# A change to a kernel

A Trainium2 kernel in raw Bass. Each change is traced through the code before it is run; then its result is given, and at the end why.

## The inputs

The reference program's inputs, by name, type and shape:

~~~text
x: float32 [64, 3, 96, 96]
cls_tok: float32 [1, 1, 192]
L0_tok_W: float32 [192, 768]
L0_tok_b: float32 [192]
L0_attn_W_Q: float32 [12, 192, 64]
L0_attn_b_Q: float32 [12, 64]
L0_attn_W_K: float32 [12, 192, 64]
L0_attn_b_K: float32 [12, 64]
L0_attn_W_V: float32 [12, 192, 64]
L0_attn_b_V: float32 [12, 64]
L0_attn_W_O: float32 [12, 64, 192]
L0_attn_b_O: float32 [192]
L0_ffn_gate_w: float32 [192, 8]
L0_ffn_gate_b: float32 [8]
L0_ffn_w1: float32 [8, 192, 768]
L0_ffn_b1: float32 [8, 768]
L0_ffn_w2: float32 [8, 768, 192]
L0_ffn_b2: float32 [8, 192]
~~~

## The kernel

This version passes the check below. Parts that the changes do not touch are left out, as marked.

~~~python
import concourse.bass as bass
from concourse import mybir
from contextlib import ExitStack
def vit_tower_kernel(nc, x, cls_tok, tok_w, tok_b, w_q, b_q, w_k, b_k, w_v, b_v, w_o, b_o,
                     gate_w, gate_b, w1, b1, w2, b2, out):
    fp32, bf16 = mybir.dt.float32, mybir.dt.bfloat16
    fp32r = mybir.dt.float32r
    i32, u32 = mybir.dt.int32, mybir.dt.uint32
    ALU = mybir.AluOpType
    ACT = mybir.ActivationFunctionType
    AX = mybir.AxisListType
    P = 128
    NI, C, IMG, _ = x.shape
    D, F_IN = tok_w.shape
    KER = 16
    STEP = IMG // KER
    T = STEP * STEP + 1
    H, _, DH = w_q.shape
    HD = H * DH
    E, _, F = w1.shape
    D1 = D - P
# ... lines 22 to 26 left out
    TT = G3 * T
    NT = -(-NI // G3)
    NIT = NT // 2
    NTOK = NI * T
    NPAD = NT * TT
    LAST = NTOK - (NT - 1) * TT
    HC = H // 2
    HB = 4
    NG = H // HB
    KH = F // P
    W2T = 2 * TT
    ROW = D + 2
    REGION = NTOK + P
# ... lines 40 to 44 left out
    assert NTILE % U == 0 and NT % 2 == 0 and ROWS_A * NI == P
# ... lines 46 to 50 left out
    queue = nc.dram_tensor("queue", [(E + 1) * REGION, ROW], fp32).ap()
    ctx = ExitStack()
    with ctx:
# ... lines 54 to 57 left out
        bank = [ctx.enter_context(nc.psum_tensor(f"bank{i}", [P, 512], fp32)) for i in range(8)]
        ident = sb("ident", [P, P])
# ... lines 60 to 65 left out
        idtab = sb("idtab", [P, NT])
# ... lines 67 to 72 left out
        assert 4 * NPAD <= 2 * E * F
        wo = sb("wo", [P, HC, D])
        gw0, gw1 = sb("gw0", [P, E]), sb("gw1", [D1 + 1, E])
# ... lines 76 to 83 left out
        w1bl = w1s[:, :].bitcast(fp32r)[0:D1 + 2, E * F:2 * E * F]
        assert XE + KF * D + 2 * D <= 2 * E * F
        WHI, WLO, WHH, WL1 = range(4)
        with nc.sbuf_tensor("wp", [P, 4, 3 * HD], fp32r) as wp:
            pass
        w2s = sb("w2s", [P, E, KH, D])
        assert 4 * 3 * HD <= E * KH * D
        b2s = sb("b2s", [P, E, D])
        slot0 = sb("slot0", [P, E])
        xq = [sb(f"xq{u}", [P, ROW]) for u in range(U)]
# ... lines 94 to 102 left out
        with ExitStack() as ca:
# ... lines 104 to 107 left out
            wraw0, wraw1 = sba("wraw0", [P, F_IN]), sba("wraw1", [D1, F_IN])
# ... lines 109 to 148 left out
            def _(sp):
# ... lines 150 to 165 left out
                for n, w in enumerate((w_q, w_k, w_v)):
# ... lines 167 to 169 left out
                    for r in range(2):
                        sp.dma_start(wraw[r * D1:(r + 1) * D1, 1, cols].rearrange("c (h e) -> c h e", h=H),
# ... lines 172 to 174 left out
                sp.dma_start(gw1[0:D1, :], gate_w[P:D, :]).then_inc(ld_small, 16)
                sp.dma_start(gw1[D1:D1 + 1, :], gate_b.rearrange("(a e) -> a e", a=1)).then_inc(ld_small, 16)
# ... lines 177 to 182 left out
                for g in range(GROUPS):
# ... lines 184 to 189 left out
                    if g == 1:
# ... lines 191 to 195 left out
                        sp.dma_start(wraw[D1:D1 + 2, 1, :], bqkv_split[:, :]).then_inc(bhl_in, 16)
# ... lines 197 to 203 left out
            def _(act):
# ... lines 205 to 207 left out
                for s in range(TILES_A + 3):
# ... lines 209 to 213 left out
                    if s == 2:
                        act.wait_ge(cls_full, 1)
                        act.wait_ge(const_pool, 5)
                        for part, rows, off in ((XHI, P, 0), (XH1, D1, P), (XHL, D1, P)):
                            last = nc.scalar.copy(xp[0:rows, part, 0:NTOK].rearrange("c (b t) -> c b t", t=T)[:, :, 0],
                                                  bank[7][0:rows, off:off + NI])
                        last.then_inc(xt_out, 1)
# ... lines 221 to 226 left out
                    if n >= 0:
                        g, pj = divmod(n, STEP)
                        act.wait_ge(lt_done, n + 1)
                        for part, rows, off in ((XHI, P, 0), (XH1, D1, P), (XHL, D1, P)):
                            last = nc.scalar.copy(columns(n, part, 0, rows),
                                                  bank[6 + n % 2][0:rows, off:off + P].rearrange("c (r b) -> c r b", r=ROWS_A))
                        last.then_inc(xt_out, 1)
                act.wait_ge(bhl_in, 16)
                nc.scalar.copy(wp[D1:D1 + 2, WL1, :], wraw[D1:D1 + 2, 1, :])
                act.wait_ge(w_acc0, 16)
            @block.gpsimd
            def _(pool):
                pool.memset(ident[:, :], 0.0).then_inc(pool_link, 1)
                pool.wait_ge(pool_link, 1)
                pool.affine_select(out=ident[:, :], in_=ident[:, :], compare_op=ALU.not_equal, fill=1.0,
# ... lines 242 to 245 left out
                pool.memset(xparts[0:D1, XH1, NTOK:NPAD], 0.0).then_inc(const_pool, 1)
                pool.wait_ge(const_pool, 4)
                pool.memset(xparts[D1:P, XH1, :], 1.0).then_inc(const_pool, 1)
# ... lines 249 to 284 left out
            def _(dve):
# ... lines 286 to 304 left out
                def low_tokens(n):
# ... lines 306 to 309 left out
                    nc.vector.tensor_tensor(columns(n, XHL, D1, P), src[0:D1, P:2 * P].rearrange("c (r b) -> c r b", r=ROWS_A),
                                            columns(n, XH1, 0, D1).bitcast(fp32), ALU.subtract).then_inc(xt_low, 1)
                for s in range(TILES_A + 4):
                    if s == 3:
# ... lines 314 to 316 left out
                        nc.vector.tensor_tensor(cls[D1:P, XHL, :], bank[7][0:D1, P:P + NI],
                                                cls[0:D1, XH1, :].bitcast(fp32), ALU.subtract).then_inc(xt_low, 1)
# ... lines 319 to 323 left out
                    if 0 <= m < 6:
                        dve.wait_ge(whi_done, m + 1)
                        cols = slice(m % 3 * HD, (m % 3 + 1) * HD)
                        rows = (P, D1)[m // 3]
                        nc.vector.tensor_tensor(wp[0:rows, (WLO, WL1)[m // 3], cols], wraw[0:rows, m // 3, cols],
                                                wp[0:rows, (WHI, WHH)[m // 3], cols].bitcast(fp32), ALU.subtract)
                    if s == 1:
# ... lines 331 to 337 left out
                        nc.vector.tensor_copy(identb[:, :], ident[0:TT, 0:TT])
                        nc.vector.tensor_copy(idtab[:, :], idtabi[:, :])
                        link(nc.vector.tensor_copy(iota8[:, :], iotai[:, :]))
                        nc.vector.tensor_scalar(slot0[:, :], iota8[:, :], float(REGION), None, ALU.mult).then_inc(const_dve, 1)
# ... lines 342 to 369 left out
            def _(pe):
                pe.wait_ge(const_pool, 1)
                pe.wait_ge(ld_tokw, 32)
                for k in range(KF):
                    nc.tensor.transpose(bank[k][:, 0:P], wraw0[:, k * P:(k + 1) * P], ident[:, :])
                    nc.tensor.transpose(bank[k][:, P:D], wraw1[:, k * P:(k + 1) * P], ident[0:D1, 0:D1]).then_inc(wt_full, 1)
                pe.wait_ge(wt_out, KF)
                for s in range(TILES_A + 3):
                    if s < TILES_A:
# ... lines 379 to 382 left out
                        for k in range(KF):
                            last = nc.tensor.transpose(bank[2 * (s % 2) + k // 4][:, (k % 4) * P:(k % 4 + 1) * P],
                                                       xc[s % 2][:, k * P:(k + 1) * P], ident[:, :])
                        last.then_inc(tr_done, 1)
                    if s == 2:
                        pe.wait_ge(cls_xn, 1)
                        nc.tensor.transpose(bank[7][:, 0:NI], clsn[:, 0:P], ident[0:NI, 0:NI])
                        nc.tensor.transpose(bank[7][0:D1, P:P + NI], clsn[:, P:D], ident[0:NI, 0:NI]).then_inc(cls_full, 1)
                    n = s - 1
                    if 0 <= n < TILES_A:
# ... lines 393 to 396 left out
                        for k in range(KF):
                            last = nc.tensor.matmul(bank[4 + n % 2][:, 0:D], pxt[n % 2][:, k, :], wtok[:, k, :],
                                                    start=(k == 0), stop=(k == KF - 1))
                        last.then_inc(emb_done, 1)
                    n = s - 3
                    if n >= 0:
# ... lines 403 to 405 left out
                        nc.tensor.transpose(bank[6 + n % 2][:, 0:P], xn[n % 2][:, 0:P], ident[:, :])
                        nc.tensor.transpose(bank[6 + n % 2][0:D1, P:2 * P], xn[n % 2][:, P:D], ident[:, :]).then_inc(lt_done, 1)
        PROJ_JOBS, ROT_JOBS, TAIL_JOBS = 5, 6, 6
        with ExitStack() as cb:
            def sbb(name, shape, dt=fp32):
                return cb.enter_context(nc.sbuf_tensor(name, shape, dt))
            def semb(name):
                return cb.enter_context(nc.semaphore(name))
# ... lines 414 to 419 left out
            rinv = [sbb(f"rinv{j}", [TT, H]) for j in range(2)]
            zt = [sbb(f"zt{j}", [P, HC, TT]) for j in range(2)]
            hb = [sbb(f"hb{j}", [TT, D]) for j in range(2)]
            h2 = [sbb(f"h2{j}", [TT, D]) for j in range(2)]
            stb = [sbb(f"stb{j}", [TT, 6]) for j in range(2)]
# ... lines 425 to 431 stand in the diff
            mx8 = [sbb(f"mx8{j}", [TT, 8]) for j in range(2)]
            ix8 = [sbb(f"ix8{j}", [TT, 8], u32) for j in range(2)]
            ixf = [sbb(f"ixf{j}", [TT, 2]) for j in range(2)]
            msk = [sbb(f"msk{j}", [TT, 2, E]) for j in range(2)]
            mskb = [sbb(f"mskb{j}", [TT, E], bf16) for j in range(2)]
            dl = [sbb(f"dl{j}", [TT, 1]) for j in range(2)]
# ... lines 438 to 444 stand in the diff
            padid = sbb("padid", [P, 1], i32)
            cntf, cnti = sbb("cntf", [1, E]), sbb("cnti", [1, E], i32)
            tilef = sbb("tilef", [1, E])
            cum = [tilef] + [sbb(f"cum{n}", [1, E]) for n in range(1, 4)]
            first = sbb("first", [1, E])
# ... lines 450 to 454 left out
            rowf = sbb("rowf", [1, NTILE])
            full = [semb(f"full{b}") for b in range(8)]
            free = [semb(f"free{b}") for b in range(8)]
            xs_ready, row1_done, p_done = semb("xs_ready"), semb("row1_done"), semb("p_done")
            even_done, scored, sub_done, exp_done = semb("even_done"), semb("scored"), semb("sub_done"), semb("exp_done")
            h2_done, mvb_done, rsb_done, xnb_done = semb("h2_done"), semb("mvb_done"), semb("rsb_done"), semb("xnb_done")
# ... lines 461 to 467 stand in the diff
            att_link, tail_link, pool_linkb = semb("att_link"), semb("tail_link"), semb("pool_link_b")
            ld_b1, b1_ready, b1_w, b1_in = semb("ld_b1"), semb("b1_ready"), semb("b1_w"), semb("b1_in")
# ... lines 470 to 475 stand in the diff
            def head_of(g, n):
                return 2 * n + g if g < 2 else 2 * HB + n
            def turn(i, jobs, k):
                return i * jobs + k
            block = cb.enter_context(nc.Block())
            @block.sync
            def _(sp):
                def load_hb(i, j, rows=TT):
                    sp.wait_ge(h2_done, i * 2 + (j + 1))
                    sp.dma_start(hb[j][0:rows, :], resid_rows[bass.ds(i * W2T + j * TT, rows), :]).then_inc(hb_in[j], 16)
                def store_h2(i, j, rows=TT):
                    sp.wait_ge(h2_done, i * 2 + (j + 3))
                    sp.dma_start(acc[bass.ds(i * W2T + j * TT, rows), :], h2[j][0:rows, :]).then_inc(acc_w[j], 16)
                for j in range(2):
                    sp.sem_inc(acc_w[j], 1)
# ... lines 491 to 494 left out
                sp.dma_start(w1b[0:D1, :, :], w1[:, P:D, :].rearrange("e c f -> c e f")).then_inc(ld_w1, 16)
                sp.dma_start(w1b[D1:P, :, :], w1[:, P:D, :].rearrange("e c f -> c e f")).then_inc(ld_w1, 16)
# ... lines 497 to 499 left out
                with sp.Fori(0, NIT - 2) as i:
# ... lines 501 to 503 left out
                store_h2(NIT - 2, 0)
                load_hb(NIT - 1, 0)
                store_h2(NIT - 2, 1)
                load_hb(NIT - 1, 1, LAST)
                sp.wait_ge(b1_w, 32)
                sp.wait_ge(hib_done, E)
                sp.dma_start(w1b[D1:D1 + 2, :, :].rearrange("a e f -> a (e f)"), b1_split[:, :]).then_inc(b1_in, 16)
                store_h2(NIT - 1, 0)
                store_h2(NIT - 1, 1, LAST)
                sp.wait_ge(pads, 1)
                sp.dma_start(queue[E * REGION:E * REGION + P, :], padrow[:, :]).then_inc(pad_w, 16)
                sp.wait_ge(tables, 1)
                for e in range(E // 2):
                    row = sp.value_load(padtab[0:1, e:e + 1], min_val=e * REGION, max_val=e * REGION + NTOK)
                    sp.dma_start(queue[bass.ds(row, P), :], padrow[:, :]).then_inc(pad_w, 16)
                sp.wait_ge(pad_w, 16 * (E // 2 + 1))
                sp.wait_ge(pad_w2, 16 * (E // 2))
                sp.wait_ge(tables, 2)
                for j in range(2):
                    sp.wait_ge(scat[j], 32 * NIT)
                row = sp.value_load(rowtab[0:1, 0:1], min_val=0, max_val=E * REGION)
                sp.dma_start(xq[0][:, :], queue[bass.ds(row, P), :]).then_inc(xq_in[0], 16)
                sp.wait_ge(b1_in, 16)
                for j in range(2):
                    sp.wait_ge(acc_w[j], 16 * NIT + 1)
            @block.gpsimd
            def _(pool):
                def copy_tokens(i):
                    nc.gpsimd.tensor_copy(xs[:, :, :], xp[:, :, bass.ds(i * W2T, W2T)]).then_inc(xs_ready, 1)
                def rstd(i, j):
                    pool.wait_ge(mvb_done, i * 2 + (j + 1))
                    settle(pool)
                    nc.gpsimd.tensor_scalar(veb[j][:, :], mvb[j][:, 1:2], EPS, None, ALU.add).then_inc(pool_linkb, 1)
                    pool.wait_ge(pool_linkb, i * 2 + (j + 1))
                    nc.gpsimd.tensor_tensor(rsb[j][:, :], veb[j][:, :], mhalf[0:TT, :], ALU.pow).then_inc(rsb_done, 1)
                def next_tokens(i):
# ... lines 540 to 604 stand in the diff
                    act.wait_ge(full[b], turn(i, jobs, k))
                    nc.scalar.copy(dst, src).then_inc(free[b], 1)
                def qk_out(i, n):
                    drain(i, n % 2, PROJ_JOBS, n // 2 + 1, qk[:, n, :, :].rearrange("p a t -> p (a t)"),
                          bank[n % 2][:, 0:2 * W2T])
# ... lines 610 to 620 left out
                def x2_out(i, k, j):
                    act.wait_ge(full[7], turn(i, TAIL_JOBS, k))
                    nc.scalar.copy(x2t0[j][:, :], bank[7][:, 0:TT])
                    nc.scalar.copy(x2t1[j][0:D1, :], bank[7][0:D1, TT:2 * TT]).then_inc(free[7], 1)
                def gate_exp(i, j):
                    act.wait_ge(dl_done, i * 2 + (j + 1))
                    nc.scalar.activation(el[j][:, 0:1], dl[j][:, :], ACT.Exp).then_inc(el_done, 1)
# ... lines 628 to 631 left out
                def body(i, tail=True, fill=qk_out, then=lambda n: None):
                    if tail:
                        x2_out(i - 1, 1, 0)
                    probs(i, 0)
                    v_out(i, 0)
                    v_out(i, 1)
                    then(0)
                    pt_out(i, 5, 1, 0)
                    pt_out(i, 6, 1, 1)
                    fill(i + 1, 0)
                    pt_out(i, 5, 2, 2)
                    probs(i, 1)
                    zt_out(i, 6, 2, 0, 0, 4)
                    zt_out(i, 5, 3, 0, 4, 2)
                    if tail:
                        gate_exp(i - 1, 0)
                    fill(i + 1, 1)
                    fill(i + 1, 2)
                    if tail:
                        x2_out(i - 1, 3, 1)
                    fill(i + 1, 3)
                    fill(i + 1, 4)
                    pt_out(i, 6, 3, 0)
                    pt_out(i, 5, 4, 1)
                    if tail:
                        gate_exp(i - 1, 1)
                    fill(i + 1, 5)
                    pt_out(i, 6, 4, 2)
                    then(1)
                    zt_out(i, 6, 5, 1, 0, 4)
                    zt_out(i, 5, 6, 1, 4, 2)
                    then(2)
                for b in range(2):
                    act.sem_inc(free[b], 1)
                for n in range(HC):
                    qk_out(0, n)
                body(0, tail=False)
                with act.Fori(1, NIT - 1) as i:
                    body(i)
# ... lines 671 to 681 left out
                body(NIT - 1, fill=lambda i, n: high_b(n), then=then)
                x2_out(NIT - 1, 1, 0)
                high_a(5)
                high_a(6)
                x2_out(NIT - 1, 3, 1)
                gate_exp(NIT - 1, 0)
                high_a(7)
                gate_exp(NIT - 1, 1)
                act.wait_ge(pads, 1)
                act.wait_ge(tables, 1)
                for e in range(E // 2, E):
                    row = act.value_load(padtab[0:1, e:e + 1], min_val=e * REGION, max_val=e * REGION + NTOK)
                    act.dma_start(queue[bass.ds(row, P), :], padrow[:, :]).then_inc(pad_w2, 16)
                act.wait_ge(pad_w2, 16 * (E // 2))
            @block.vector
            def _(dve):
                ATT_LINKS, TAIL_LINKS = 6, 16
                count = {"att": 0, "tail": 0}
# ... lines 700 to 703 left out
                def link_tail(i, ins):
                    count["tail"] += 1
                    ins.then_inc(tail_link, 1)
                    dve.wait_ge(tail_link, i * TAIL_LINKS + count["tail"])
                def sub_max(i, j):
                    dve.wait_ge(scored, i * 2 + (j + 1))
                    for g in range(NG):
                        sv = bank[2 + g][0:TT, 0:HB * TT].rearrange("q (h k) -> q h k", h=HB)
                        last = nc.vector.reduce_max(mx[j][:, g * HB:(g + 1) * HB], sv, AX.X)
                    link_att(i, last)
                    for g in range(NG):
                        sv = bank[2 + g][0:TT, 0:HB * TT].rearrange("q (h k) -> q h k", h=HB)
                        mb = mx[j][:, g * HB:(g + 1) * HB].rearrange("q (h o) -> q h o", o=1).to_broadcast([TT, HB, TT])
                        last = nc.vector.tensor_tensor(pr[j][:, g * HB:(g + 1) * HB, :], sv, mb, ALU.subtract)
                    last.then_inc(sub_done, 1)
                def norm_probs(i, j):
                    dve.wait_ge(exp_done, i * 2 + (j + 1))
                    link_att(i, nc.vector.reduce_sum(rinv[j][:, :], pr[j][:, :, :], AX.X))
                    link_att(i, nc.vector.reciprocal(rinv[j][:, :], rinv[j][:, :]))
# ... lines 723 to 725 left out
                def o_out(i, b, k, j):
                    dve.wait_ge(full[b], turn(i, ROT_JOBS, k))
                    dve.wait_ge(hb_in[j], (i + 1) * 16)
                    dve.wait_ge(acc_w[j], i * 16 + 1)
                    nc.vector.tensor_tensor(h2[j][:, :], bank[b][0:TT, 0:D], hb[j][:, :], ALU.add).then_inc(free[b], 1)
                    dve.wait_ge(free[b], turn(i, ROT_JOBS, k + 1))
                    nc.vector.bn_stats(stb[j][:, :], h2[j][:, :]).then_inc(h2_done, 1)
# ... lines 733 to 743 stand in the diff
                    nc.vector.tensor_copy(lg[j][:, :], bank[7][0:TT, 0:E]).then_inc(free[7], 1)
                    dve.wait_ge(free[7], turn(i, TAIL_JOBS, k + 1))
                    settle(dve)
                    link_tail(i, nc.vector.max(mx8[j][:, :], lg[j][:, :]))
                    nc.vector.tensor_tensor(dl[j][:, :], mx8[j][:, 1:2], mx8[j][:, 0:1], ALU.subtract).then_inc(dl_done, 1)
                    link_tail(i, nc.vector.max_index(ix8[j][:, :], mx8[j][:, :], lg[j][:, :]))
                    link_tail(i, nc.vector.tensor_copy(ixf[j][:, :], ix8[j][:, 0:2]))
                    for n in range(2):
# ... lines 752 to 758 stand in the diff
                    for n in range(2):
                        last = nc.vector.tensor_tensor_reduce(out=s8[j][:, 1 + n, :], in0=msk[j][:, n, :], in1=s8[j][:, 0, :],
                                                              scale=1.0, scalar=0.0, op0=ALU.mult, op1=ALU.add,
# ... lines 762 to 773 stand in the diff
                    w = w1bl[0:D1, e * F:(e + 1) * F]
                    nc.vector.tensor_tensor(w, w1b[0:D1, e, :], w1bh[0:D1, e * F:(e + 1) * F].bitcast(fp32), ALU.subtract)
                def low_a(e):
                    dve.wait_ge(hia_done, e + 1)
                    w = w1al[:, e * F:(e + 1) * F]
                    nc.vector.tensor_tensor(w, w1a[:, e, :], w1ah[:, e * F:(e + 1) * F].bitcast(fp32), ALU.subtract)
                def low_parts(n0, n1):
                    for n in range(n0, n1):
                        if n < E:
# ... lines 783 to 792 stand in the diff
                    norm_probs(i, 0)
# ... lines 794 to 811 stand in the diff
                    assert count["att"] == ATT_LINKS
                def link(ins):
                    count["tables"] += 1
                    ins.then_inc(link_b, 1)
                    dve.wait_ge(link_b, count["tables"])
                def tables_out():
# ... lines 818 to 834 left out
                    link(nc.vector.scalar_tensor_tensor(rowf[:, :], et[:, :], float(REGION), rowf[:, :], ALU.mult, ALU.add))
# ... lines 836 to 838 left out
                for j in range(2):
                    nc.vector.memset(x2t1[j][D1:D1 + 1, :], 1.0).then_inc(row1_done, 1)
                count["tables"] = 0
                dve.sem_inc(sub_done, 1)
                dve.sem_inc(h2_done, 2)
                for b in (5, 6, 7):
                    dve.sem_inc(free[b], 1)
                dve.wait_ge(ld_b1, 16)
                link(nc.vector.tensor_copy(b1hl[:, 0, :].bitcast(fp32r), b1r[:, :]))
                nc.vector.tensor_tensor(b1hl[:, 1, :].bitcast(fp32r), b1r[:, :], b1hl[:, 0, :], ALU.subtract).then_inc(b1_ready, 1)
# ... lines 849 to 873 stand in the diff
            def _(pe):
                mm = nc.tensor.matmul
                def start(i, b, jobs, k):
                    pe.wait_ge(free[b], turn(i, jobs, k))
                def mm_parts(o, w, x, x_stationary):
                    steps = ((WHI, XHI, P), (WLO, XHI, P), (WHI, XLO, P), (WHH, XHL, P), (WL1, XH1, D1 + 2))
                    for n, (wn, xn_, rows) in enumerate(steps):
                        pair = (w(wn, rows), x(xn_, rows))
                        last = mm(o, *(pair[::-1] if x_stationary else pair), start=(n == 0), stop=(n == len(steps) - 1))
                    return last
                def qk_proj(i, c):
                    b, k = c % 2, c // 2 + 1
                    start(i, b, PROJ_JOBS, k)
                    for n in range(2):
                        o = bank[b][:, n * W2T:(n + 1) * W2T]
                        cols = slice(n * HD + c * P, n * HD + (c + 1) * P)
                        last = mm_parts(o, lambda part, rows: wp[0:rows, part, cols],
                                        lambda part, rows: xp[0:rows, part, bass.ds(i * W2T, W2T)], False)
                    last.then_inc(full[b], 1)
                def v_proj(i, j):
                    for b in range(2):
# ... lines 895 to 897 left out
                        mm_parts(o, lambda part, rows: wp[0:rows, part, cols],
                                 lambda part, rows: xs[0:rows, part, j * TT:(j + 1) * TT], True).then_inc(full[b], 1)
                def scores(i, j):
# ... lines 901 to 903 left out
                    def head(g, n):
                        h = head_of(g, n)
                        rows = slice(DH * (h % 2), DH * (h % 2 + 1))
                        q = qk[rows, h // 2, 0, j * TT:(j + 1) * TT]
                        k = qk[rows, h // 2, 1, j * TT:(j + 1) * TT]
# ... lines 909 to 917 left out
                    for n in range(HB):
                        last = head(1, n)
                    last.then_inc(scored, 1)
                def pt_job(i, b, k, j, g):
                    pe.wait_ge(p_done, i * 2 + (j + 1))
                    start(i, b, ROT_JOBS, k)
                    for n in range(HB):
                        last = nc.tensor.transpose(bank[b][0:TT, n * TT:(n + 1) * TT], pr[j][:, g * HB + n, :], ident[0:TT, 0:TT])
                    last.then_inc(full[b], 1)
                def pv_job(i, b, k, j, chunks, pt_turns):
# ... lines 928 to 930 left out
                    for m, c in enumerate(chunks):
                        for half in range(2):
                            h = 2 * c + half
                            g, n = (half, c) if h < 2 * HB else (2, h - 2 * HB)
                            last = mm(bank[b][DH * half:DH * (half + 1), m * TT:(m + 1) * TT], vs[j][:, h, :], pt[g][:, n, :],
                                      start=True, stop=True)
                    last.then_inc(full[b], 1)
                def o_job(i, b, k, j, zt_turns):
                    for zb, zk in zt_turns:
                        pe.wait_ge(free[zb], turn(i, ROT_JOBS, zk + 1))
                    start(i, b, ROT_JOBS, k)
# ... lines 942 to 952 stand in the diff
                    mm(bank[7][0:TT, 0:E], x2t1[j][:, :], gw1[:, :], start=False, stop=True).then_inc(full[7], 1)
                def rank_job(i, k, j, rows=TT):
                    pe.wait_ge(mask_done, i * 2 + (j + 1))
# ... lines 956 to 967 stand in the diff
                    if tail:
                        gate_job(i - 1, 2, 0)
                    scores(i, 1)
                    v_proj(i, 1)
                    pt_job(i, 5, 1, 0, 0)
                    pt_job(i, 6, 1, 0, 1)
                    if more:
                        qk_proj(i + 1, 0)
                    pt_job(i, 5, 2, 0, 2)
                    pe.wait_ge(free[0], turn(i, PROJ_JOBS, 5))
                    pe.wait_ge(free[1], turn(i, PROJ_JOBS, 5))
                    pv_job(i, 6, 2, 0, range(4), [(5, 1), (6, 1)])
                    pv_job(i, 5, 3, 0, range(4, HC), [(5, 2)])
                    if more:
# ... lines 982 to 988 stand in the diff
                        gate_job(i - 1, 4, 1)
                    if more:
                        qk_proj(i + 1, 4)
                    pt_job(i, 6, 3, 1, 0)
                    pt_job(i, 5, 4, 1, 1)
                    if tail:
                        rank_job(i - 1, 5, 0)
                    if more:
# ... lines 997 to 999 left out
                    if tail:
                        rank_job(i - 1, 6, 1)
                    pe.wait_ge(free[0], turn(i, PROJ_JOBS, 6))
                    pe.wait_ge(free[1], turn(i, PROJ_JOBS, 6))
                    pv_job(i, 6, 5, 1, range(4), [(6, 3), (5, 4)])
                    pv_job(i, 5, 6, 1, range(4, HC), [(6, 4)])
                pe.wait_ge(ld_small, 16 * 4)
# ... lines 1007 to 1021 stand in the diff
        with ExitStack() as cc:
            def sbc(name, shape, dt=fp32):
                return cc.enter_context(nc.sbuf_tensor(name, shape, dt))
            def semc(name):
                return cc.enter_context(nc.semaphore(name))
            idx = [sbc(f"idx{u}", [P, 1], u32) for u in range(U)]
# ... lines 1028 to 1030 left out
            xh1 = [sbc(f"xh1{u}", [D1 + 2, P], fp32r) for u in range(2)]
# ... lines 1032 to 1046 left out
            def _(sp):
                def load_rows(t, u):
                    row = sp.value_load(rowtab[0:1, bass.ds(t, 1)], min_val=0, max_val=E * REGION)
                    sp.dma_start(xq[u][:, :], queue[bass.ds(row, P), :]).then_inc(xq_in[u], 16)
                for u in range(1, U):
                    load_rows(u, u)
                with sp.Fori(0, NLOOP - 1) as i:
# ... lines 1054 to 1058 left out
            def _(pool):
                pool.sem_inc(added, U)
                with pool.Fori(0, NLOOP) as i:
                    for u in range(U):
                        pool.wait_ge(y_scaled, i * U + (u + 3))
                        pool.sem_inc(settled, 1)
                        nc.gpsimd.indirect_dma_start(
                            out=acc[:, :], out_offset=bass.IndirectOffsetOnAxis(idx[u][:, :], 0),
                            in_=yout[u][:, :], in_offset=None, bounds_check=NTOK + P - 1, oob_is_err=True,
                            compute_op=ALU.add).then_inc(sent[u], 16)
                        pool.wait_ge(sent[u], i * 16 + 16)
                        pool.sem_inc(added, 1)
            @block.scalar
            def _(act):
                def step(i, u):
                    t = i * U + u
                    act.wait_ge(h_full, t + 1)
                    for n in range(2):
                        last = nc.scalar.activation(hid[:, n * F // 2:(n + 1) * F // 2],
                                                    bank[1 + 2 * (u % 2) + n][:, 0:F // 2], ACT.Gelu)
                    last.then_inc(gelu_done, 1)
# ... lines 1080 to 1089 left out
                act.sem_inc(gelu_done, 1)
                act.sem_inc(y_scaled, 2)
                step(0, 0)
                def body(i, more=True):
                    for u in range(U):
                        rest(i, u)
                        if u < U - 1:
                            step(i, u + 1)
                        elif more:
                            step(i + 1, 0)
                        scale(i, u)
                with act.Fori(0, NLOOP - 1) as i:
                    body(i)
                body(NLOOP - 1, more=False)
            @block.vector
            def _(dve):
                LINKS = 2
                def rows_in(i, u):
# ... lines 1108 to 1111 left out
                    nc.vector.tensor_copy(xh1[v][0:D1, :], bank[0][0:D1, P:2 * P]).then_inc(link_c, 1)
                    nc.vector.tensor_copy(xhl[v][0:D1, :], bank[0][0:D1, P:2 * P]).then_inc(link_c, 1)
                    dve.wait_ge(link_c, t * LINKS + 2)
                    nc.vector.tensor_tensor(xl0[v][:, :], bank[0][:, 0:P], xh0[v][:, :].bitcast(fp32), ALU.subtract)
                    nc.vector.tensor_tensor(xhl[v][D1:P, :], bank[0][0:D1, P:2 * P], xh1[v][0:D1, :].bitcast(fp32),
# ... lines 1117 to 1124 left out
                def add_bias(i, u):
                    t = i * U + u
                    e = dve.value_load(exptab[0:1, bass.ds(t, 1)], min_val=0, max_val=E - 1)
                    dve.wait_ge(y_full, t + 1)
                    dve.wait_ge(y_scaled, t + 1)
                    nc.vector.tensor_tensor(ysum[u % 2][:, :], bank[7][:, 0:D],
                                            b2s[:, :, :].rearrange("p e d -> p (e d)")[:, bass.ds(e * D, D)],
                                            ALU.add).then_inc(y_added, 1)
                for v in range(2):
                    nc.vector.memset(xh1[v][D1:D1 + 2, :].bitcast(fp32), 1.0)
                dve.sem_inc(y_added, 1)
                dve.sem_inc(xt_ready, 1)
                rows_in(0, 0)
                rows_in(0, 1)
                def body(i, more=True):
                    for u in range(U):
                        rest(i, u)
                        if u < U - 2:
                            rows_in(i, u + 2)
                        elif more:
                            rows_in(i + 1, u + 2 - U)
                        add_bias(i, u)
                with dve.Fori(0, NLOOP - 1) as i:
                    body(i)
                body(NLOOP - 1, more=False)
            @block.tensor
            def _(pe):
                mm = nc.tensor.matmul
                w2_f = w2s[:, :, :, :].rearrange("p e k d -> p (e k d)")
                def transpose_rows(i, u):
# ... lines 1155 to 1157 left out
                    nc.tensor.transpose(bank[0][:, 0:P], xq[u][:, 0:P], ident[:, :])
                    nc.tensor.transpose(bank[0][0:D1, P:2 * P], xq[u][:, P:D], ident[:, :]).then_inc(xt_full, 1)
                def up(i, u, e):
# ... lines 1161 to 1163 left out
                    for n in range(2):
                        o = bank[1 + 2 * (u % 2) + n][:, 0:F // 2]
                        cols = bass.ds(e * F + n * F // 2, F // 2)
# ... lines 1167 to 1170 left out
                        last = mm(o, xh1[v][:, :], w1bl[:, cols], start=False, stop=True)
                    last.then_inc(h_full, 1)
                def transpose_hidden(i, u):
                    t = i * U + u
                    pe.wait_ge(gelu_done, t + 2)
                    for k in range(KH):
                        last = nc.tensor.transpose(bank[5 + k // 4][:, (k % 4) * P:(k % 4 + 1) * P],
                                                   hid[:, k * P:(k + 1) * P], ident[:, :])
                        if k in (3, KH - 1):
                            last.then_inc(ht_full, 1)
                def down(i, u, e):
# ... lines 1182 to 1185 left out
                    for k in range(KH):
                        last = mm(bank[7][:, 0:D], hidt[:, k, :], w2_f[:, bass.ds(e * (KH * D) + k * D, D)],
                                  start=(k == 0), stop=(k == KH - 1))
                    last.then_inc(y_full, 1)
                def expert(t):
                    return pe.value_load(exptab[0:1, bass.ds(t, 1)], min_val=0, max_val=E - 1)
                def body(i, more=True):
                    for u in range(U):
                        transpose_hidden(i, u)
                        if u < U - 2:
                            transpose_rows(i, u + 2)
                        elif more:
                            transpose_rows(i + 1, u + 2 - U)
                        if u < U - 1:
                            up(i, u + 1, expert(i * U + u + 1))
                        elif more:
                            up(i + 1, 0, expert((i + 1) * U))
                        down(i, u, expert(i * U + u))
# ... lines 1204 to 1207 left out
                with pe.Fori(0, NLOOP - 1) as i:
                    body(i)
                body(NLOOP - 1, more=False)
# ... lines 1211 to 1229 left out
~~~

## The check

Each version is built for the chip and then run in the instruction-level simulator with its race detector on. The run must end, and the outputs must be finite and agree with the reference within bounds. A version can fail by a data race, a semaphore race, a deadlock, NaN or inf, wrong values, a read of memory that it has not written, or a refusal by the build. The simulator fills memory that was never written with NaN and refuses most reads of bytes that still belong to an earlier tile.

## Change 1, to the kernel above

~~~diff
--- before.py
+++ after.py
@@ -425,7 +425,7 @@
             mvb = [sbb(f"mvb{j}", [TT, 2]) for j in range(2)]
             veb = [sbb(f"veb{j}", [TT, 1]) for j in range(2)]
             rsb = [sbb(f"rsb{j}", [TT, 1]) for j in range(2)]
-            xr = [[sbb(f"xr{j}{k}", [TT, ROW]) for k in range(2)] for j in range(2)]
+            xr = [[[sbb(f"xr{p}{j}{k}", [TT, ROW]) for k in range(2)] for j in range(2)] for p in range(2)]
             x2t0 = [sbb(f"x2t0{j}", [P, TT]) for j in range(2)]
             x2t1 = [sbb(f"x2t1{j}", [D1 + 1, TT]) for j in range(2)]
             lg = [sbb(f"lg{j}", [TT, E]) for j in range(2)]
@@ -438,7 +438,7 @@
             el = [sbb(f"el{j}", [TT, 2]) for j in range(2)]
             s8 = [sbb(f"s8{j}", [TT, 3, E]) for j in range(2)]
             slf = [sbb(f"slf{j}", [TT, 2]) for j in range(2)]
-            sli = [sbb(f"sli{j}", [TT, 2], u32) for j in range(2)]
+            sli = [[sbb(f"sli{p}{j}", [TT, 2], u32) for j in range(2)] for p in range(2)]
             b1r = sbb("b1r", [P, E * F // P])
             b1hl = sbb("b1hl", [P, 2, E * F // P])
             padrow = sbb("padrow", [P, ROW])
@@ -461,7 +461,6 @@
             mask_done, dl_done, el_done = semb("mask_done"), semb("dl_done"), semb("el_done")
             slot_done, row_done = semb("slot_done"), semb("row_done")
             scat = [semb(f"scat{j}") for j in range(2)]
-            xr_free = [semb(f"xr_free{j}") for j in range(2)]
             settled = {e.engine: semb(f"settled{n}") for n, e in enumerate((nc.vector, nc.gpsimd))}
             hb_in = [semb(f"hb_in{j}") for j in range(2)]
             acc_w = [semb(f"acc_w{j}") for j in range(2)]
@@ -470,6 +469,8 @@
             iotas, pads, pad_w, link_b = semb("iotas"), semb("pads"), semb("pad_w"), semb("link_b")
             pad_w2 = semb("pad_w2")
             hia_done, hib_done = semb("hia_done"), semb("hib_done")
+            NPAIR = (NIT - 3) // 2
+            assert NIT % 2 == 1
             def settle(engine):
                 engine.sem_inc(settled[engine.engine], 1)
             POOL_LOW = 3
@@ -540,65 +541,60 @@
                     pool.wait_ge(full[1], turn(i, PROJ_JOBS, PROJ_JOBS))
                     settle(pool)
                     copy_tokens(i + 1)
-                def row_copies(i, j):
+                def row_copies(i, j, p):
                     pool.wait_ge(xnb_done, i * 2 + (j + 1))
                     settle(pool)
-                    nc.gpsimd.tensor_copy(xr[j][1][:, 0:D], xr[j][0][:, 0:D])
+                    nc.gpsimd.tensor_copy(xr[p][j][1][:, 0:D], xr[p][j][0][:, 0:D])
                     for k in range(2):
-                        last = nc.gpsimd.tensor_copy(xr[j][k][:, D + 1:D + 2], idtab[0:TT, bass.ds(i * 2 + j, 1)])
+                        last = nc.gpsimd.tensor_copy(xr[p][j][k][:, D + 1:D + 2], idtab[0:TT, bass.ds(i * 2 + j, 1)])
                     last.then_inc(row_done, 1)
-                def send_rows(i, j, rows=TT):
+                def send_rows(i, j, p, rows=TT):
                     pool.wait_ge(row_done, i * 2 + (j + 1))
                     pool.wait_ge(slot_done, i * 2 + (j + 1))
                     settle(pool)
                     for k in range(2):
                         nc.gpsimd.indirect_dma_start(
-                            out=queue[:, :], out_offset=bass.IndirectOffsetOnAxis(sli[j][0:rows, k:k + 1], 0),
-                            in_=xr[j][k][0:rows, :], in_offset=None,
+                            out=queue[:, :], out_offset=bass.IndirectOffsetOnAxis(sli[p][j][0:rows, k:k + 1], 0),
+                            in_=xr[p][j][k][0:rows, :], in_offset=None,
                             bounds_check=(E + 1) * REGION - 1, oob_is_err=True).then_inc(scat[j], 16)
                 def low_a(e):
                     pool.wait_ge(hia_done, e + 1)
                     w = w1al[:, e * F:(e + 1) * F]
                     nc.gpsimd.tensor_tensor(w, w1a[:, e, :], w1ah[:, e * F:(e + 1) * F].bitcast(fp32), ALU.subtract)
-                def rows_left(i, j):
-                    pool.wait_ge(scat[j], i * 32 + 32)
-                    pool.sem_inc(xr_free[j], 1)
-                def body(i, tail=True, more=True):
-                    if tail:
-                        row_copies(i - 1, 0)
+                def body(i, p, tail=True, more=True):
+                    if tail:
+                        row_copies(i - 1, 0, 1 - p)
                         rstd(i - 1, 1)
                     if more:
                         next_tokens(i)
                     if tail:
-                        row_copies(i - 1, 1)
-                        send_rows(i - 1, 0)
+                        row_copies(i - 1, 1, 1 - p)
+                        send_rows(i - 1, 0, 1 - p)
                     rstd(i, 0)
                     if tail:
-                        rows_left(i - 1, 0)
-                        send_rows(i - 1, 1)
-                        rows_left(i - 1, 1)
+                        send_rows(i - 1, 1, 1 - p)
                 copy_tokens(0)
-                for j in range(2):
-                    pool.sem_inc(xr_free[j], 1)
                 pool.iota(tii[:, :], pattern=[[1, NTILE]], base=0, channel_multiplier=0).then_inc(iotas, 1)
                 pool.memset(padrow[:, :], 0.0).then_inc(iotas, 1)
                 pool.iota(padid[:, :], pattern=[[0, 1]], base=NTOK, channel_multiplier=1).then_inc(iotas, 1)
                 pool.wait_ge(iotas, 3)
                 pool.tensor_copy(padrow[:, D + 1:D + 2], padid[:, :]).then_inc(pads, 1)
-                body(0, tail=False)
-                with pool.Fori(1, NIT - 1) as i:
-                    body(i)
-                body(NIT - 1, more=False)
-                row_copies(NIT - 1, 0)
+                body(0, 0, tail=False)
+                with pool.Fori(0, NPAIR) as n:
+                    body(n * 2 + 1, 1)
+                    body(n * 2 + 2, 0)
+                body(NIT - 2, (NIT - 2) % 2)
+                body(NIT - 1, (NIT - 1) % 2, more=False)
+                row_copies(NIT - 1, 0, (NIT - 1) % 2)
                 low_a(0)
                 rstd(NIT - 1, 1)
-                row_copies(NIT - 1, 1)
+                row_copies(NIT - 1, 1, (NIT - 1) % 2)
                 for e in range(1, POOL_LOW):
                     low_a(e)
-                send_rows(NIT - 1, 0)
-                send_rows(NIT - 1, 1, LAST)
+                send_rows(NIT - 1, 0, (NIT - 1) % 2)
+                send_rows(NIT - 1, 1, (NIT - 1) % 2, LAST)
                 for j in range(2):
-                    rows_left(NIT - 1, j)
+                    pool.wait_ge(scat[j], 32 * NIT)
             @block.scalar
             def _(act):
                 def drain(i, b, jobs, k, dst, src):
@@ -733,11 +729,12 @@
                     dve.wait_ge(h2_done, i * 2 + (j + 3))
                     settle(dve)
                     nc.vector.bn_aggr(mvb[j][:, :], stb[j][:, :]).then_inc(mvb_done, 1)
-                def norm(i, j):
+                def norm(i, j, p, reused=True):
                     dve.wait_ge(rsb_done, i * 2 + (j + 1))
                     dve.wait_ge(mvb_done, i * 2 + (j + 1))
-                    dve.wait_ge(xr_free[j], i + 1)
-                    nc.vector.tensor_scalar(xr[j][0][:, 0:D], h2[j][:, :], mvb[j][:, 0:1], rsb[j][:, 0:1],
+                    if reused:
+                        dve.wait_ge(scat[j], i * 32 - 32)
+                    nc.vector.tensor_scalar(xr[p][j][0][:, 0:D], h2[j][:, :], mvb[j][:, 0:1], rsb[j][:, 0:1],
                                             ALU.subtract, ALU.mult).then_inc(xnb_done, 1)
                 def route(i, k, j):
                     dve.wait_ge(full[7], turn(i, TAIL_JOBS, k))
@@ -752,7 +749,7 @@
                         last = nc.vector.tensor_scalar(msk[j][:, n, :], iota8[0:TT, :], ixf[j][:, n:n + 1], None, ALU.is_equal)
                     link_tail(i, last)
                     nc.vector.tensor_tensor(mskb[j][:, :], msk[j][:, 0, :], msk[j][:, 1, :], ALU.add).then_inc(mask_done, 1)
-                def slots(i, k, j):
+                def slots(i, k, j, p):
                     dve.wait_ge(full[7], turn(i, TAIL_JOBS, k))
                     link_tail(i, nc.vector.tensor_tensor(s8[j][:, 0, :], bank[7][0:TT, 0:E], slot0[0:TT, :], ALU.add))
                     nc.vector.tensor_tensor(slot0[:, :], bank[7][:, E:2 * E], slot0[:, :], ALU.add).then_inc(free[7], 1)
@@ -762,12 +759,12 @@
                                                               accum_out=slf[j][:, n:n + 1])
                     link_tail(i, last)
                     dve.wait_ge(free[7], turn(i, TAIL_JOBS, k + 1))
-                    nc.vector.tensor_copy(sli[j][:, :], slf[j][:, :])
-                def weights(i, j):
+                    nc.vector.tensor_copy(sli[p][j][:, :], slf[j][:, :])
+                def weights(i, j, p):
                     dve.wait_ge(el_done, i * 2 + (j + 1))
                     link_tail(i, nc.vector.tensor_scalar(el[j][:, 1:2], el[j][:, 0:1], 1.0, None, ALU.add))
-                    link_tail(i, nc.vector.reciprocal(xr[j][0][:, D:D + 1], el[j][:, 1:2]))
-                    nc.vector.tensor_tensor(xr[j][1][:, D:D + 1], el[j][:, 0:1], xr[j][0][:, D:D + 1],
+                    link_tail(i, nc.vector.reciprocal(xr[p][j][0][:, D:D + 1], el[j][:, 1:2]))
+                    nc.vector.tensor_tensor(xr[p][j][1][:, D:D + 1], el[j][:, 0:1], xr[p][j][0][:, D:D + 1],
                                             ALU.mult).then_inc(slot_done, 1)
                 def low_b(e):
                     dve.wait_ge(hib_done, e + 1)
@@ -783,10 +780,10 @@
                             low_b(n)
                         else:
                             low_a(n - E + POOL_LOW)
-                def body(i, tail=True, low=None):
+                def body(i, p, tail=True, low=None, reused=True):
                     count["att"] = count["tail"] = 0
                     if tail:
-                        norm(i - 1, 0)
+                        norm(i - 1, 0, 1 - p, reused)
                     sub_max(i, 0)
                     if tail:
                         o_out(i - 1, 6, 6, 1)
@@ -794,18 +791,18 @@
                     sub_max(i, 1)
                     if tail:
                         route(i - 1, 2, 0)
-                        norm(i - 1, 1)
+                        norm(i - 1, 1, 1 - p, reused)
                     norm_probs(i, 1)
                     if tail:
                         route(i - 1, 4, 1)
-                        slots(i - 1, 5, 0)
-                        weights(i - 1, 0)
+                        slots(i - 1, 5, 0, 1 - p)
+                        weights(i - 1, 0, 1 - p)
                     if low:
                         low(0, 2)
                     o_out(i, 5, 5, 0)
                     if tail:
-                        slots(i - 1, 6, 1)
-                        weights(i - 1, 1)
+                        slots(i - 1, 6, 1, 1 - p)
+                        weights(i - 1, 1, 1 - p)
                         assert count["tail"] == TAIL_LINKS
                     if low:
                         low(2, 5)
@@ -849,25 +846,29 @@
                 dve.wait_ge(iotas, 1)
                 nc.vector.tensor_copy(tif[:, :], tii[:, :])
                 nc.vector.tensor_scalar(first[:, :], iota8[0:1, :], -float(REGION), float(P - 1), ALU.mult, ALU.add)
-                body(0, tail=False)
-                with dve.Fori(1, NIT - 1) as i:
-                    body(i)
-                body(NIT - 1, low=low_parts)
+                body(0, 0, tail=False)
+                body(1, 1, reused=False)
+                body(2, 0)
+                with dve.Fori(1, NPAIR) as n:
+                    body(n * 2 + 1, 1)
+                    body(n * 2 + 2, 0)
+                body(NIT - 2, (NIT - 2) % 2)
+                body(NIT - 1, (NIT - 1) % 2, low=low_parts)
                 last_tail = NIT - 1
                 count["tail"] = 0
-                norm(last_tail, 0)
+                norm(last_tail, 0, last_tail % 2)
                 low_parts(5, 9)
                 o_out(last_tail, 6, 6, 1)
                 route(last_tail, 2, 0)
                 low_parts(9, 10)
-                norm(last_tail, 1)
+                norm(last_tail, 1, last_tail % 2)
                 low_parts(10, 11)
                 route(last_tail, 4, 1)
-                slots(last_tail, 5, 0)
-                weights(last_tail, 0)
-                slots(last_tail, 6, 1)
+                slots(last_tail, 5, 0, last_tail % 2)
+                weights(last_tail, 0, last_tail % 2)
+                slots(last_tail, 6, 1, last_tail % 2)
                 nc.vector.tensor_copy(padtab[:, :], slot0[0:1, :]).then_inc(tables, 1)
-                weights(last_tail, 1)
+                weights(last_tail, 1, last_tail % 2)
                 tables_out()
                 low_parts(11, 13)
             @block.tensor
@@ -942,11 +943,11 @@
                     for c in range(HC):
                         last = mm(bank[b][0:TT, 0:D], zt[j][:, c, :], wo[:, c, :], start=(c == 0), stop=(c == HC - 1))
                     last.then_inc(full[b], 1)
-                def x2_job(i, k, j):
+                def x2_job(i, k, j, p):
                     pe.wait_ge(xnb_done, i * 2 + (j + 1))
                     start(i, 7, TAIL_JOBS, k)
-                    nc.tensor.transpose(bank[7][:, 0:TT], xr[j][0][:, 0:P], ident[0:TT, 0:TT])
-                    nc.tensor.transpose(bank[7][0:D1, TT:2 * TT], xr[j][0][:, P:D], ident[0:TT, 0:TT]).then_inc(full[7], 1)
+                    nc.tensor.transpose(bank[7][:, 0:TT], xr[p][j][0][:, 0:P], ident[0:TT, 0:TT])
+                    nc.tensor.transpose(bank[7][0:D1, TT:2 * TT], xr[p][j][0][:, P:D], ident[0:TT, 0:TT]).then_inc(full[7], 1)
                 def gate_job(i, k, j):
                     start(i, 7, TAIL_JOBS, k)
                     mm(bank[7][0:TT, 0:E], x2t0[j][:, :], gw0[:, :], start=True, stop=False)
@@ -956,12 +957,12 @@
                     start(i, 7, TAIL_JOBS, k)
                     mm(bank[7][0:TT, 0:E], tri[0:rows, :], mskb[j][0:rows, :], start=True, stop=True)
                     mm(bank[7][:, E:2 * E], onesb[0:rows, :], mskb[j][0:rows, :], start=True, stop=True).then_inc(full[7], 1)
-                def body(i, tail=True, more=True):
+                def body(i, p, tail=True, more=True):
                     pe.wait_ge(free[0], turn(i, PROJ_JOBS, 4))
                     pe.wait_ge(free[1], turn(i, PROJ_JOBS, 4))
                     scores(i, 0)
                     if tail:
-                        x2_job(i - 1, 1, 0)
+                        x2_job(i - 1, 1, 0, 1 - p)
                         o_job(i - 1, 6, 6, 1, [(6, 5), (5, 6)])
                     pe.wait_ge(xs_ready, i + 1)
                     v_proj(i, 0)
@@ -982,7 +983,7 @@
                         qk_proj(i + 1, 1)
                         qk_proj(i + 1, 2)
                     if tail:
-                        x2_job(i - 1, 3, 1)
+                        x2_job(i - 1, 3, 1, 1 - p)
                     if more:
                         qk_proj(i + 1, 3)
                     if tail:
@@ -1007,15 +1008,17 @@
                 for c in range(HC):
                     qk_proj(0, c)
                 pe.wait_ge(row1_done, 2)
-                body(0, tail=False)
-                with pe.Fori(1, NIT - 1) as i:
-                    body(i)
-                body(NIT - 1, more=False)
+                body(0, 0, tail=False)
+                with pe.Fori(0, NPAIR) as n:
+                    body(n * 2 + 1, 1)
+                    body(n * 2 + 2, 0)
+                body(NIT - 2, (NIT - 2) % 2)
+                body(NIT - 1, (NIT - 1) % 2, more=False)
                 last_tail = NIT - 1
                 o_job(last_tail, 6, 6, 1, [(6, 5), (5, 6)])
-                x2_job(last_tail, 1, 0)
+                x2_job(last_tail, 1, 0, last_tail % 2)
                 gate_job(last_tail, 2, 0)
-                x2_job(last_tail, 3, 1)
+                x2_job(last_tail, 3, 1, last_tail % 2)
                 gate_job(last_tail, 4, 1)
                 rank_job(last_tail, 5, 0)
                 rank_job(last_tail, 6, 1, LAST)
~~~

### Trace

1. The hunks, in order.
- `xr` goes from `xr[j][k]` to `xr[p][j][k]`: four more tiles of [TT, ROW] fp32.
- `sli` becomes `sli[p][j]`: two more [TT, 2] tiles.
- Both `xr_free[j]` semaphores go. `NPAIR = (NIT - 3) // 2` and `assert NIT % 2 == 1` arrive.
- Pool: `row_copies`, `send_rows` and `body` take a parity. `rows_left` goes, with its wait on `scat[j]` and its `sem_inc(xr_free[j])`. The loop becomes pairs, and the end waits `scat[j] >= 32 * NIT`.
- Vector: `norm` waits `scat[j] >= i * 32 - 32` unless `reused=False`. `slots` and `weights` take a parity, and the loop is peeled and paired.
- Tensor: `x2_job` takes a parity, with the same pairing.

2. Loop coverage. For NIT = 9, NPAIR = 3. Pool and tensor run body 0, then n = 0, 1, 2 gives 1..6, then 7 and 8. That covers every index once. Vector runs 0, 1, 2, then n = 1, 2 gives 3..6, then 7 and 8. `NIT - 2` is 7, right after `2 * NPAIR = 6`. The three engines agree, and the untouched scalar loop still runs 1..NIT-2 between its ends.

3. Parity. Body i with p = i % 2 handles tail tile i-1 in set 1-p = (i-1) % 2. Body 1 passes p = 1, so tile 0 uses set 0; body 2 passes 0, so tile 1 uses set 1. The literals in `body(n * 2 + 1, 1)` and `body(n * 2 + 2, 0)` match. The last tail uses `last_tail % 2`, which equals `(NIT - 1) % 2` on pool; with NIT odd both are 0. Writers and readers of one tile name one buffer.

4. Are all columns of the new tiles written before a scatter reads them? `norm` writes `xr[p][j][0][:, 0:D]`, `row_copies` writes `xr[p][j][1][:, 0:D]` and column D+1 of both, and `weights` writes column D of both. `send_rows` waits `row_done` and `slot_done` at i*2+j+1. `sli[p][j]` is written in `slots`, before the `weights` that raises `slot_done` on the same engine, with two `link_tail` waits between. Each set is complete on its first use, and NaN has no way in here.

5. Counts of `row_done`, `slot_done` and `xnb_done`: one per (i, j), in order j = 0 then j = 1. Pool body i does `row_copies(i-1, 0)`, then `row_copies(i-1, 1)`, then the sends. Tile 0 gives 1 and 2, tile 1 gives 3 and 4. These are unchanged.

6. Does removing the pool's waits deadlock anything? No wait on `xr_free` remains in the printed diff. `norm(i)` needs scatters 0..i-2. Scatter i-2 is issued in pool body i-1 and needs vector `weights(i-2)` from vector body i-1, while `norm(i)` sits in vector body i+1. The producer is earlier on both queues, so no cycle appears.

7. The value waited for. Each `send_rows(i, j)` raises `scat[j]` by 2 * 16 = 32. After tiles 0..i-2 the total is 32 * (i-1) = i * 32 - 32. For i = 2 the wait is 32, for i = 3 it is 64, and for i = 1 it is 0, trivially met. `reused=False` skips i = 0, where the value would be -32. As a total the arithmetic is right.

8. Can another increment fill that total? Take `norm(3, 0)`, which overwrites `xr[1][0][0]`, read by the scatter of tile 1. It waits `scat[0] >= 64`, meant as tiles 0 and 1. By then, which scatters on `scat[0]` may have been issued? Vector body 4 begins with `norm(3, 0)`. Tile 2's `slot_done` was raised by `weights(2, 0)` in vector body 3, and its `row_done` by the pool. Pool body 3 can therefore issue `send_rows(2, 0)` before vector reaches `norm(3, 0)`, so tile 2 increments the same `scat[0]`.

9. Is tile 2's scatter held until tile 1's has completed? The old pool stream had `rows_left(i - 1, 0)` waiting for `i * 32`, which drained each scatter before a later one on that semaphore. In the new pool stream `send_rows` itself has only `row_done` and `slot_done` waits before its scatters. On the vector side, `norm(2, 0)` waited `scat[0] >= 32`, which covers tile 0 only. Nothing printed makes scatter 2 wait for scatter 1.

10. Does the shared pool queue supply the order? The Trainium skill's DMA page says two DMAs through the same engine are not ordered in their writes, that nothing orders DMAs across the 16 engines, and that a DMA's semaphore counts engines finishing independently. It gives this exact case: with two DMAs in flight on one semaphore, a threshold for the earlier one can pass on early increments of the later one. Here `scat[0] = 64` can be 32 from tile 0, 31 from tile 1 and 1 from tile 2. The wait passes while one engine of tile 1 may still be reading `xr[1][0]`, and `norm(3, 0)` overwrites it.

11. Does another condition hide this? `norm` also waits `rsb_done` and `mvb_done`, which come from the statistics of tile 3 and not from a scatter. Apart from the first raise at the start, the old `xr_free` token was raised by pool only after a drained total, so increments of a later tile could not contribute. The same reasoning applies to `sli[p][j]`: `slots(3, ...)` has no wait on `scat` beyond the one in `norm(3)`.

12. Other partial waits on shared DMA semaphores. `hb_in[j]` and `acc_w[j]` are issued behind `h2_done`, which the vector raises after waiting the prior value, so one is in flight. The final waits `scat[j] >= 32 * NIT` on pool and sync are full totals, which no mixture can meet early. Only the new `norm` wait is an intermediate value with later increments able to be in flight.

13. `queue` writes of adjacent tiles may now overlap in time. The slots come from `slot0` plus the rank, advanced per tile, so their rows are distinct, and the k = 0 and k = 1 scatters already ran together.

14. PE reads of the recycled set: `x2_job(1)` finishes before `full[7]`, which leads to `route(1)` on vector, long before `norm(3)`. Pool's copy from `xr[p][j][0]` precedes its `row_done` and then the scatter.

15. Space: four tiles of ROW * 4 bytes plus 16 bytes per partition. With D1 + 2 at most 128, ROW is at most 256, so this is at most about 4 KiB. The allocation total is not printed and cannot be formed.

16. Weighing: indices, parities and counts hold. The fault is the intermediate wait on `scat[j]`, which increments of tiles i-2 and i-1 can both satisfy, with the overwrite of `xr` as its consequence. The detector would be expected to name the semaphore first. The remaining doubts are whether it treats scatters of one queue as ordered, and the unseen space total. The forecast is a semaphore race on `scat`.

Verdict before the run: it fails with a semaphore race (chance of passing: 27 in 100).

### Result

The version failed with a semaphore race.

~~~text
SemaphoreRace: DVE (I-2236) waits for semaphore $179 scat0 >= 32, which can be met by Pool (I-1428) (incremented it to 16), Pool (I-1431) (incremented it to 32) and also by Pool (I-1495) (incremented it to 48), Pool (I-1498) (incremented it to 64): on hardware the wait may pass after either.
~~~

## Trying a fix

Steps 8 to 10 found it. DVE I-2236 is `norm(2, 0)` waiting for 32; Pool I-1428 and I-1431 are tile 0's scatters, I-1495 and I-1498 tile 1's, all on `scat0`. Each buffer parity needs its own semaphore; draining in Pool would undo the overlap.

~~~diff
--- before.py
+++ after.py
@@ -461,5 +461,5 @@
             mask_done, dl_done, el_done = semb("mask_done"), semb("dl_done"), semb("el_done")
             slot_done, row_done = semb("slot_done"), semb("row_done")
-            scat = [semb(f"scat{j}") for j in range(2)]
+            scat = [[semb(f"scat{p}{j}") for j in range(2)] for p in range(2)]
             settled = {e.engine: semb(f"settled{n}") for n, e in enumerate((nc.vector, nc.gpsimd))}
             hb_in = [semb(f"hb_in{j}") for j in range(2)]
@@ -522,5 +522,6 @@
                 sp.wait_ge(tables, 2)
                 for j in range(2):
-                    sp.wait_ge(scat[j], 32 * NIT)
+                    for p in range(2):
+                        sp.wait_ge(scat[p][j], 32 * ((NIT + 1 - p) // 2))
                 row = sp.value_load(rowtab[0:1, 0:1], min_val=0, max_val=E * REGION)
                 sp.dma_start(xq[0][:, :], queue[bass.ds(row, P), :]).then_inc(xq_in[0], 16)
@@ -557,5 +558,5 @@
                             out=queue[:, :], out_offset=bass.IndirectOffsetOnAxis(sli[p][j][0:rows, k:k + 1], 0),
                             in_=xr[p][j][k][0:rows, :], in_offset=None,
-                            bounds_check=(E + 1) * REGION - 1, oob_is_err=True).then_inc(scat[j], 16)
+                            bounds_check=(E + 1) * REGION - 1, oob_is_err=True).then_inc(scat[p][j], 16)
                 def low_a(e):
                     pool.wait_ge(hia_done, e + 1)
@@ -595,5 +596,6 @@
                 send_rows(NIT - 1, 1, (NIT - 1) % 2, LAST)
                 for j in range(2):
-                    pool.wait_ge(scat[j], 32 * NIT)
+                    for p in range(2):
+                        pool.wait_ge(scat[p][j], 32 * ((NIT + 1 - p) // 2))
             @block.scalar
             def _(act):
@@ -734,5 +736,5 @@
                     dve.wait_ge(mvb_done, i * 2 + (j + 1))
                     if reused:
-                        dve.wait_ge(scat[j], i * 32 - 32)
+                        dve.wait_ge(scat[p][j], i * 16 - 16 * p)
                     nc.vector.tensor_scalar(xr[p][j][0][:, 0:D], h2[j][:, :], mvb[j][:, 0:1], rsb[j][:, 0:1],
                                             ALU.subtract, ALU.mult).then_inc(xnb_done, 1)
~~~

On `scat[p][j]`, tile i's scatters follow `norm(i, j, p)` through `xnb_done` and `row_done`, so none can fill its wait. Counts fit: tiles 2 and 3 wait for 32, and the final totals are 32 times each parity's tile count. Two new semaphores replace the two `xr_free` ones. A left-out use of `scat`, or a data race the first message hid, remains possible; the ordering argument outweighs both. Chance of passing: 85 in 100.

The patched version passed the check.

The pass confirms that a wait on one parity's semaphore is free of the other tile's increments; the patched version was not run on a chip. The patch cures the fault: scatters of two adjacent tiles can still be in flight together, so no overlap of the change is given up. The `sp` and `pool` totals had to follow the split, and no run tested those hunks alone. The printed lines show no other place to mend.

## Why change 1 failed

The deciding rule is in the Trainium skill's DMA page: engines finish independently, so two DMAs in flight on one semaphore can fill an earlier threshold. Before the change `scat[j]` was shared too, but `rows_left` waited for `i * 32 + 32` on Pool before the next tile's scatter on it, and only then raised `xr_free`. A chip could overwrite `xr` while a scatter still reads it; not run.

The trace in hindsight. The forecast was right, and steps 8 to 10 decided it. The worked pair was `norm(3, 0)` at 64; the message shows the same fault one tile earlier.

Step 9 is false in "`norm(2, 0)` waited `scat[0] >= 32`, which covers tile 0 only": increments of tile 1 can meet 32 too, so it does not even guarantee tile 0.

The result settles the doubt in step 16 about scatters of one queue being treated as ordered, as far as this wait goes: their increments on `scat0` are not. The space total rested on left-out allocations; the patched version, which keeps the added tiles, built and passed, so it fits.

To carry over. When a change removes the drain between successive DMAs on one semaphore, check every intermediate threshold for increments of a later DMA that may already be in flight. An increment that a wait does not count is safe when it is ordered after the wait, or after the increments that the wait counts. Here a semaphore for each parity leaves only later scatters that follow the wait; a drain that remains would put the later scatter after the counted ones.
